# A change to a kernel

A Trainium2 kernel in Tile for eight cores. Each change is traced through the code before it is run; then its result is given, and at the end why.

## The inputs

From the reference program:

~~~python
kernel_name = 'mk_hybrid_d1_jaxref_r8_706317'
~~~

The reference program's inputs, by name, type and shape, before any split over the cores:

~~~text
L0_attn_a_hidden_states: bfloat16 [8, 256, 256]
L0_attn_a_wq: bfloat16 [256, 256]
L0_attn_a_wk: bfloat16 [256, 256]
L0_attn_a_wv: bfloat16 [256, 256]
L0_attn_a_wo: bfloat16 [256, 256]
L0_attn_a_bern_u: bfloat16 [1, 16]
L0_attn_b_wq: bfloat16 [256, 3072]
L0_attn_b_wkv_a: bfloat16 [256, 128]
L0_attn_b_wkv_b: bfloat16 [64, 4096]
L0_attn_b_wo: bfloat16 [2048, 256]
L0_attn_b_kv_norm_scale: bfloat16 [64]
L0_ffn_W_gate: bfloat16 [16, 256]
L0_ffn_W_qkv: bfloat16 [768, 256]
~~~

## The kernel

This version passes the check below. Parts that the changes do not touch are left out, as marked.

~~~python
import ml_dtypes
import numpy as np
from concourse import mybir
F32 = mybir.dt.float32
BF = mybir.dt.bfloat16
H = mybir.dt.float16
U32 = mybir.dt.uint32
ALU = mybir.AluOpType
AX = mybir.AxisListType
AF = mybir.ActivationFunctionType
ALL = ("core_a", "core_b", "hbm")
NEG = -1.0e30
def input_shard_spec():
    return {
        "L0_attn_a_hidden_states": (ALL, None, None),
        "L0_attn_b_wq": (None, ALL),
        "L0_attn_b_wkv_b": (None, ALL),
        "L0_attn_b_wo": (ALL, None),
    }
def _consts():
    p = np.arange(128)
    parts = {}
# ... lines 23 to 26 left out
    parts["mask8"] = np.repeat((p[:, None] // 16 == np.arange(8)[None, :]).astype(np.float32)[:, :, None], 160, 2).reshape(128, 1280)
    m16 = np.zeros((128, 2, 16), np.float32)
    for hg in range(2):
        m16[p, hg, hg * 8 + p // 16] = 1
    parts["m16"] = m16.reshape(128, 32)
    blkm = np.zeros((128, 256), np.float32)
    for h in range(16):
        blkm[h, h * 16:h * 16 + 16] = 1
    parts["blkm"] = blkm
    rk = np.zeros((128, 128), np.float32)
    rk[0:16, 1:] = 1.0 / 128.0
    parts["rk"] = rk
    vb = np.zeros((128, 4, 4, 17), np.float32)
    for j in range(4):
        vb[j * 32:j * 32 + 25, :, j, :] = 1
    parts["vbe"] = vb.reshape(128, 272)
    n1 = sum(v.shape[1] for v in parts.values())
    q = p[:, None]
    k = p[None, :]
    parts["cneg"] = np.where(k > q, NEG, 0.0)
    parts["cnegT"] = np.where(q > k, NEG, 0.0)
    parts["msum"] = (q % 16 == k % 16).astype(np.float32)
    parts["irep"] = np.repeat(np.arange(16), 16)[None, :].repeat(128, 0)
    fb = 1.0 / 10000.0 ** (np.arange(0, 64, 2, dtype=np.float32) / 64)
    angb = np.arange(256, dtype=np.float32)[None, :] * fb[p % 32][:, None]
    angn = np.arange(256, dtype=np.float32)[:, None] * fb[np.arange(64) % 32][None, :]
    tk = np.concatenate([np.cos(angn), np.sin(angn)], 1).reshape(2, 128, 128).transpose(1, 0, 2)
    tabB = np.concatenate([np.cos(angb), np.sin(angb), tk.reshape(128, 256)], 1).astype(np.float16)
    offs, o = {}, 0
    for name, v in parts.items():
        offs[name] = (o, v.shape[1])
        o += v.shape[1]
    return np.concatenate(list(parts.values()), 1).astype(ml_dtypes.bfloat16), offs, n1, tabA.astype(np.float32), tabB
def kernel(tc, ins, outs):
    nc = tc.nc
# ... lines 62 to 67 left out
    with tc.sbuf_pool(name="cst", bufs=1) as cp, tc.sbuf_pool(name="wrk", bufs=2) as wp, tc.psum_pool(name="ps", bufs=1) as pp:
        def ps_sn():
            return pp.tile([128, 512], F32, name="sn", tag="sn", bufs=2)
        def ps_st():
            return pp.tile([128, 512], F32, name="st", tag="st", bufs=2)
        def ps_o():
            return pp.tile([128, 512], F32, name="po", tag="po", bufs=1)
        def ps_mm(dt=F32):
            return pp.tile([128, 512 if dt == F32 else 1024], dt, name="mm", tag="mm", bufs=3)
        mm = nc.tensor.matmul
        V, S, G, T = nc.vector, nc.scalar, nc.gpsimd, nc.tensor
        cb = cp.tile([128, blob.shape[1]], BF, name="cb")
        def C(name):
            o, n = offs[name]
            return cb[:, o:o + n]
        x0 = cp.tile([128, 2, 256], BF, name="x0")
        nc.sync.dma_start(out=x0[:], in_=xin[0].rearrange("(t p) d -> p t d", p=128))
        wraw = {}
        def load_w(name, eng):
            w = ins[name]
            r = w.shape[0] // 128
            t = cp.tile([128, r, 256], BF, name="raw_" + name)
            eng.dma_start(out=t[:], in_=w.rearrange("(t p) d -> p t d", p=128))
            wraw[name] = t
        io = offs["ident"][1]
        nc.scalar.dma_start(out=cb[:, 0:io], in_=cdram[:, 0:io])
        load_w("L0_attn_a_wq", nc.scalar)
        load_w("L0_attn_a_wk", nc.sync)
        nc.scalar.dma_start(out=cb[:, io:n1], in_=cdram[:, io:n1])
        tabA = cp.tile([128, 2, 256], F32, name="tabA")
        nc.scalar.dma_start(out=tabA[:], in_=tdram[:].rearrange("p (a b) -> p a b", a=2))
        load_w("L0_attn_a_wv", nc.sync)
        vbe = cp.tile([128, 4, 4, 17], BF, name="vbe")
        vo = offs["vbe"][0]
        nc.sync.dma_start(out=vbe[:], in_=cdram[:, vo:vo + 272].rearrange("p (a b c) -> p a b c", a=4, b=4))
        bu = cp.tile([16, 1], BF, name="bu")
        nc.sync.dma_start(out=bu[:], in_=ins["L0_attn_a_bern_u"].rearrange("o h -> h o"), allow_slow_non_contiguous=True)
        wqb = cp.tile([128, 2, 384], BF, name="wqb")
        nc.scalar.dma_start(out=wqb[:], in_=ins["L0_attn_b_wq"].rearrange("(t p) d -> p t d", p=128))
        wkvb = cp.tile([64, 512], BF, name="wkvb")
        nc.sync.dma_start(out=wkvb[:], in_=ins["L0_attn_b_wkv_b"][:])
        wob = cp.tile([128, 2, 256], BF, name="wob")
# ... lines 110 to 113 left out
        tabB = cp.tile([128, 3, 256], H, name="tabB")
        nc.scalar.dma_start(out=tabB[:], in_=tbdram[:].rearrange("p (a b) -> p a b", a=3))
        wg_raw = cp.tile([16, 256], BF, name="wg_raw")
        nc.sync.dma_start(out=wg_raw[:], in_=ins["L0_ffn_W_gate"][:])
        wkvx = cp.tile([128, 2, 192], BF, name="wkvx")
        nc.sync.dma_start(out=wkvx[:, :, 0:128], in_=ins["L0_attn_b_wkv_a"].rearrange("(t p) d -> p t d", p=128))
        scl = cp.tile([128, 64], BF, name="scl")
        nc.sync.dma_start(out=scl[:], in_=ins["L0_attn_b_kv_norm_scale"][:].rearrange("(o d) -> o d", o=1).to_broadcast([128, 64]))
        ident = C("ident")
        ident16 = cp.tile([128, 128], H, name="ident16")
        G.tensor_copy(out=ident16[:], in_=ident)
        ident16 = ident16[:]
        ident32 = cp.tile([128, 128], F32, name="ident32")
        G.tensor_copy(out=ident32[:], in_=ident)
        neghalf = cp.tile([128, 1], F32, name="neghalf")
        G.memset(neghalf[:], -0.5)
        vbd = cp.tile([128, 256], H, name="vbd")
        G.memset(vbd[:], 0.0)
        dummy = cp.tile([128, 1], F32, name="dummy")
        S.activation(out=dummy[:], in_=neghalf[:], func=AF.Exp)
        va_m = cp.tile([128, 16, 17], H, name="va_m")
        va_l = cp.tile([128, 16, 17], H, name="va_l")
        G.memset(va_m[:, :, 16:17], 1.0)
        G.memset(va_l[:, :, 16:17], 0.0)
        vbdl = cp.tile([128, 256], H, name="vbdl")
        G.memset(vbdl[:], 0.0)
        def rsqrt(var_ap, eps, scale=None):
            ve = wp.tile([128, 1], F32, name="ve")
            if scale is None:
                V.tensor_scalar(out=ve[:], in0=var_ap, scalar1=eps, scalar2=None, op0=ALU.add)
            else:
                V.tensor_scalar(out=ve[:], in0=var_ap, scalar1=scale, scalar2=eps, op0=ALU.mult, op1=ALU.add)
            rs = wp.tile([128, 1], F32, name="rs", bufs=4)
            G.tensor_tensor(out=rs[:], in0=ve[:], in1=neghalf[:], op=ALU.pow)
            return rs
        def ln_t(x_ap, hi, lo=None, clamp=False):
            st = wp.tile([128, 6], F32, name="bst")
            V.bn_stats(out=st[:], in_=x_ap)
            mv = wp.tile([128, 2], F32, name="bmv")
            V.bn_aggr(out=mv[:], in_=st[:])
            rs = rsqrt(mv[:, 1:2], 1e-5)
            dt = H if lo is None else F32
            h = wp.tile([128, 256], dt, name="hln" if lo is None else "hln32")
            V.tensor_scalar(out=h[:], in0=x_ap, scalar1=mv[:, 0:1], scalar2=rs[:], op0=ALU.subtract, op1=ALU.mult)
            if clamp:
                V.tensor_scalar(out=h[:], in0=h[:], scalar1=-10000.0, scalar2=10000.0, op0=ALU.max, op1=ALU.min)
            tp = ps_mm(dt)
            for i in range(2):
                T.transpose(tp[:, i * 128:i * 128 + 128], h[:, i * 128:i * 128 + 128], ident16 if lo is None else ident32[:])
            src = tp[:, 0:256].rearrange("p (a b) -> p a b", a=2)
            if lo is None:
                V.tensor_copy(out=hi, in_=src)
            else:
                S.copy(out=hi, in_=src)
                V.tensor_tensor(out=lo, in0=src, in1=hi, op=ALU.subtract)
        def transpose_w(raw, nrow, dst, eng):
            for half in range(2):
                for r0 in range(0, nrow, 4):
                    n = min(4, nrow - r0)
                    tp = ps_mm(BF)
                    for r in range(n):
                        T.transpose(tp[:, r * 128:r * 128 + 128], raw[:, r0 + r, half * 128:half * 128 + 128], ident)
                    if eng == "v":
                        V.tensor_copy(out=dst[:, half, r0 * 128:(r0 + n) * 128], in_=tp[:, 0:n * 128])
                    else:
                        S.copy(out=dst[:, half, r0 * 128:(r0 + n) * 128], in_=tp[:, 0:n * 128])
        def rot_cols(dst, src, n, d2, eng):
            s4 = src.rearrange("p a (n d) -> p a n d", n=n)
            d4 = dst.rearrange("p a (n d) -> p a n d", n=n)
            eng.tensor_scalar(out=d4[:, :, :, 0:d2], in0=s4[:, :, :, d2:2 * d2], scalar1=-1.0, scalar2=None, op0=ALU.mult)
            eng.tensor_copy(out=d4[:, :, :, d2:2 * d2], in_=s4[:, :, :, 0:d2])
        hT = cp.tile([128, 2, 256], H, name="hTa")
        hTl = cp.tile([128, 2, 256], H, name="hTal")
        wqT = cp.tile([128, 2, 256], BF, name="wqT")
        wqR = cp.tile([128, 2, 256], BF, name="wqR")
        wkT = cp.tile([128, 2, 256], BF, name="wkT")
        wkR = cp.tile([128, 2, 256], BF, name="wkR")
        wvT = cp.tile([128, 2, 256], BF, name="wvT")
# ... lines 192 to 197 left out
        transpose_w(wraw["L0_attn_a_wv"], 2, wvT, "s")
        def proj(ps, w):
            for hg in range(2):
                for half in range(2):
                    for x in (hT, hTl):
                        mm(ps[:, hg * 256:hg * 256 + 256], lhsT=w[:, half, hg * 128:hg * 128 + 128], rhs=x[:, half, :], start=half == 0 and x is hT, stop=half == 1 and x is hTl)
        pk, pkr, pq, pqr = ps_st(), ps_st(), ps_sn(), ps_sn()
# ... lines 205 to 208 left out
        ka = wp.tile([128, 2, 160], F32, name="ka", bufs=1)
        kb = wp.tile([128, 2, 160], F32, name="kb", bufs=1)
        kr = cp.tile([128, 2, 160], H, name="kr")
        krl = cp.tile([128, 2, 160], H, name="krl")
# ... lines 213 to 216 left out
        V.tensor_tensor(out=ka[:], in0=ka[:], in1=kb[:], op=ALU.add)
        S.copy(out=kr[:], in_=ka[:])
        V.tensor_tensor(out=krl[:], in0=ka[:], in1=kr[:], op=ALU.subtract)
        qa = wp.tile([128, 2, 256], F32, name="qa", bufs=1)
        qb = wp.tile([128, 2, 256], F32, name="qb", bufs=1)
        qr = cp.tile([128, 2, 256], H, name="qr")
        qrl = cp.tile([128, 2, 256], H, name="qrl")
        V.tensor_tensor(out=qa[:], in0=pq[:].rearrange("p (a b) -> p a b", a=2), in1=tabA[:, 0, None, :].to_broadcast([128, 2, 256]), op=ALU.mult)
        V.tensor_tensor(out=qb[:], in0=pqr[:].rearrange("p (a b) -> p a b", a=2), in1=tabA[:, 1, None, :].to_broadcast([128, 2, 256]), op=ALU.mult)
        V.tensor_tensor(out=qa[:], in0=qa[:], in1=qb[:], op=ALU.add)
        S.copy(out=qr[:], in_=qa[:])
        V.tensor_tensor(out=qrl[:], in0=qa[:], in1=qr[:], op=ALU.subtract)
        kbd = cp.tile([128, 2, 8, 160], H, name="kbd")
        kbe = cp.tile([128, 2, 8, 32], H, name="kbe")
        kbdl = cp.tile([128, 2, 8, 160], H, name="kbdl")
        kbel = cp.tile([128, 2, 8, 32], H, name="kbel")
        m8 = C("mask8").rearrange("p (a b) -> p a b", a=8)
        for hg in range(2):
# ... lines 235 to 239 left out
        for half in range(2):
            for x in (hT, hTl):
                mm(pv[:, 0:256], lhsT=x[:, half, 128:256], rhs=wvT[:, half, :], start=half == 0 and x is hT, stop=False)
        hTe = cp.tile([128, 2, 2, 128], H, name="hTe")
        pe = ps_mm()
        for half in range(2):
# ... lines 246 to 248 left out
        for half in range(2):
            for i, x in enumerate((hT, hTl)):
                mm(pe[0:16, 256:512], lhsT=x[:, half, 128:129].to_broadcast([128, 16]), rhs=wvT[:, half, :], start=half == 0 and i == 0, stop=half == 1 and i == 1)
        vb32 = wp.tile([128, 4, 4, 16], F32, name="vb32", bufs=1)
        vbh = cp.tile([128, 4, 4, 17], H, name="vbh")
        vbl = cp.tile([128, 4, 4, 17], H, name="vbl")
        V.tensor_tensor(out=vb32[:], in0=pe[:, 0:256].rearrange("p (a b c) -> p a b c", a=4, b=4), in1=vbe[:, :, :, 0:16], op=ALU.mult)
        G.tensor_copy(out=vbh[:, :, :, 16:17], in_=vbe[:, :, :, 16:17])
        G.memset(vbl[:, :, :, 16:17], 0.0)
        S.copy(out=vbh[:, :, :, 0:16], in_=vb32[:])
        V.tensor_tensor(out=vbl[:, :, :, 0:16], in0=vb32[:], in1=vbh[:, :, :, 0:16], op=ALU.subtract)
        q255 = cp.tile([128, 2, 2, 16], H, name="q255")
# ... lines 261 to 263 left out
        for hg in range(2):
# ... lines 265 to 267 left out
        nm255 = cp.tile([16, 1], F32, name="nm255")
        V.tensor_reduce(out=nm255[:], in_=p255[0:16, 0:153], axis=AX.X, op=ALU.max, negate=True)
        nb255 = cp.tile([16, 1], F32, name="nb255")
        V.tensor_scalar(out=nb255[:], in0=nm255[:], scalar1=0.25, scalar2=None, op0=ALU.mult)
        e255 = cp.tile([16, 160], F32, name="e255")
        z255 = cp.tile([16, 1], F32, name="z255")
        S.activation(out=e255[:, 0:153], in_=p255[0:16, 0:153], func=AF.Exp, bias=nb255[:], scale=0.25, accum_out=z255[:])
        sws = cp.tile([16, 4], F32, name="sws")
        V.reduce_sum(out=sws[:, 0:1], in_=e255[:, 1:128], axis=AX.X)
        V.tensor_scalar(out=sws[:, 1:2], in0=z255[:], scalar1=1e-6, scalar2=None, op0=ALU.mult)
        V.scalar_tensor_tensor(out=sws[:, 2:3], in0=sws[:, 0:1], scalar=1.0 / 127.0, in1=sws[:, 1:2], op0=ALU.mult, op1=ALU.add)
        V.reciprocal(out=sws[:, 3:4], in_=sws[:, 2:3])
        pb = cp.tile([16, 2], F32, name="pb")
        V.tensor_scalar(out=pb[:, 0:1], in0=e255[:, 0:1], scalar1=sws[:, 3:4], scalar2=1.0, op0=ALU.mult, op1=ALU.min)
        V.tensor_tensor(out=pb[:, 1:2], in0=pb[:, 0:1], in1=bu[:], op=ALU.is_gt)
        vb255 = wp.tile([16, 256], F32, name="vb255", bufs=1)
        V.scalar_tensor_tensor(out=vb255[:], in0=pe[0:16, 256:512], scalar=pb[:, 1:2], in1=C("blkm")[0:16, :], op0=ALU.mult, op1=ALU.mult)
        V.tensor_copy(out=vbd[0:16, :], in_=vb255[:])
        V.tensor_tensor(out=vbdl[0:16, :], in0=vb255[:], in1=vbd[0:16, :], op=ALU.subtract)
# ... lines 287 to 289 left out
        S.copy(out=va_m[:, :, 0:16], in_=pv3)
        V.tensor_tensor(out=va_l[:, :, 0:16], in0=pv3, in1=va_m[:, :, 0:16], op=ALU.subtract)
        woT = cp.tile([128, 2, 256], BF, name="woT")
        x1 = [cp.tile([128, 256], F32, name=f"x1_{t}") for t in range(2)]
        def normalise(po, dt, name):
            o3 = po[:, 0:272].rearrange("p (a b) -> p a b", a=16)
            rec = wp.tile([128, 16], F32, name="rec")
            V.reciprocal(out=rec[:], in_=o3[:, :, 16])
            y = wp.tile([128, 256], dt, name=name)
            V.tensor_tensor(out=y[:].rearrange("p (a b) -> p a b", a=16), in0=o3[:, :, 0:16], in1=rec[:, :, None].to_broadcast([128, 16, 16]), op=ALU.mult)
            return y
        def attn_a(qt):
            po = ps_o()
            for hg in range(2):
                nm = wp.tile([128, 8], BF, name="nmA", bufs=3)
                qs = qr[:, hg, qt * 128:qt * 128 + 128]
                ql = qrl[:, hg, qt * 128:qt * 128 + 128]
                for a, b in ((0, 3), (3, 6), (6, 8)):
                    sn = ps_sn()
                    n = (b - a) * 153
                    mm(sn[:, 0:n], lhsT=qs, rhs=kbd[:, hg, a:b, 0:153], start=True, stop=True)
                    V.tensor_reduce(out=nm[:, a:b], in_=sn[:, 0:n].rearrange("p (a b) -> p a b", b=153), axis=AX.X, op=ALU.max, negate=True)
                nme = wp.tile([128, 8, 32], BF, name="nme")
                G.tensor_copy(out=nme[:], in_=nm[:, :, None].to_broadcast([128, 8, 32]))
                ste = ps_st()
                for e in range(2):
                    o = ste[:, e * 128:e * 128 + 128]
                    ke = kbe[:, hg, 4 * e:4 * e + 4, :].rearrange("p a b -> p (a b)")
                    mm(o, lhsT=ke, rhs=qs, start=True, stop=False)
                    mm(o, lhsT=ke, rhs=ql, start=False, stop=False)
                    mm(o, lhsT=kbel[:, hg, 4 * e:4 * e + 4, :].rearrange("p a b -> p (a b)"), rhs=qs, start=False, stop=False)
                    mm(o, lhsT=nme[:, 4 * e:4 * e + 4, :].rearrange("p a b -> p (a b)"), rhs=ident, start=False, stop=True)
                pte = wp.tile([128, 256], H, name="pte", bufs=3)
                S.activation(out=pte[:], in_=ste[:, 0:256], func=AF.Exp, scale=0.25)
                for e in range(2):
                    st = ps_st()
                    for i in range(4):
                        j = 4 * e + i
                        o = st[:, i * 128:i * 128 + 128]
                        mm(o, lhsT=kbd[:, hg, j, 0:128], rhs=qs, start=True, stop=False)
                        mm(o, lhsT=kbd[:, hg, j, 0:128], rhs=ql, start=False, stop=False)
                        mm(o, lhsT=kbdl[:, hg, j, 0:128], rhs=qs, start=False, stop=False)
                        mm(o, lhsT=nm[:, j:j + 1].to_broadcast([128, 128]), rhs=ident, start=False, stop=True)
                    pt = wp.tile([128, 512], H, name="pt", bufs=6)
                    S.activation(out=pt[:], in_=st[:], func=AF.Exp, scale=0.25)
                    g = 2 * hg + e
                    mm(po[:, g * 68:g * 68 + 68], lhsT=pte[:, e * 128:e * 128 + 128], rhs=vbh[:, g].rearrange("p a b -> p (a b)"), start=True, stop=False, skip_group_check=True)
                    mm(po[:, g * 68:g * 68 + 68], lhsT=pte[:, e * 128:e * 128 + 128], rhs=vbl[:, g].rearrange("p a b -> p (a b)"), start=False, stop=False, skip_group_check=True)
                    for i in range(4):
                        h = 8 * hg + 4 * e + i
                        mm(po[:, h * 17:h * 17 + 17], lhsT=pt[:, i * 128:i * 128 + 128], rhs=va_m[:, h, :], start=False, stop=False, skip_group_check=True)
                        mm(po[:, h * 17:h * 17 + 17], lhsT=pt[:, i * 128:i * 128 + 128], rhs=va_l[:, h, :], start=False, stop=i == 3, skip_group_check=True)
            y = normalise(po, F32, "ya")
            tp = ps_mm()
            for i in range(2):
                T.transpose(tp[:, i * 128:i * 128 + 128], y[:, i * 128:i * 128 + 128], ident32[:])
            yT = wp.tile([128, 256], H, name="yTa")
            yTl = wp.tile([128, 256], H, name="yTal")
            S.copy(out=yT[:], in_=tp[:, 0:256])
            V.tensor_tensor(out=yTl[:], in0=tp[:, 0:256], in1=yT[:], op=ALU.subtract)
            pw = ps_mm()
            for i in range(2):
                mm(pw[:, 0:256], lhsT=yT[:, i * 128:i * 128 + 128], rhs=woT[:, i, :], start=i == 0, stop=False)
                mm(pw[:, 0:256], lhsT=yTl[:, i * 128:i * 128 + 128], rhs=woT[:, i, :], start=False, stop=i == 1)
            V.tensor_tensor(out=x1[qt][:], in0=pw[:, 0:256], in1=x0[:, qt, :], op=ALU.add)
        wfT = cp.tile([128, 2, 768], BF, name="wfT")
        wgT = cp.tile([128, 2, 16], BF, name="wgT")
        gp = cp.tile([128, 1024], H, name="gp")
        gall = cp.tile([128, 8, 1024], H, name="gall")
        def prep_gather():
            wqn = cp.tile([128, 2, 256], BF, name="wqn")
            for h in range(2):
                tp = ps_mm(BF)
                for half in range(2):
                    T.transpose(tp[:, half * 128:half * 128 + 128], wqb[:, half, h * 192:h * 192 + 128], ident)
                S.copy(out=wqn[:, h, :], in_=tp[:, 0:256])
            wkn = cp.tile([128, 4, 64], BF, name="wkn")
            tp = ps_mm(BF)
            for i in range(4):
                T.transpose(tp[:, i * 64:i * 64 + 64], wkvb[0:64, i * 128:i * 128 + 128], ident[0:64, 0:64])
            S.copy(out=wkn[:].rearrange("p a b -> p (a b)"), in_=tp[:, 0:256])
            wvz = cp.tile([128, 2, 128], BF, name="wvz")
            G.memset(wvz[:], 0.0)
# ... lines 373 to 381 left out
            S.copy(out=gp[:, 0:256], in_=pa[:, 0:256])
            S.copy(out=gp[:, 768:1024], in_=pa[:, 256:512])
            w4 = wqb[:].rearrange("p a (n d) -> p a n d", n=2)
            pe4 = gp[:, 256:512].rearrange("p (a n d) -> p a n d", a=2, n=2)
            ro4 = gp[:, 512:768].rearrange("p (a n d) -> p a n d", a=2, n=2)
            for half in range(2):
                G.tensor_copy(out=pe4[:, half], in_=w4[:, half, :, 128:192])
                G.tensor_copy(out=ro4[:, half, :, 32:64], in_=w4[:, half, :, 128:160])
                G.tensor_scalar(out=ro4[:, half, :, 0:32], in0=w4[:, half, :, 160:192], scalar1=-1.0, scalar2=None, op0=ALU.mult)
            with tc.collective(replica_groups=[list(range(8))], shared_outs=[gall[:]], sems=1) as cc:
                (recv,) = cc.sems
                n = cc.remote_dma_broadcast_einops(gall[:], gp[:], remote_sem=recv, repeat="R p f -> S p R f")
                cc.wait_inc(recv, 16, acquire=[gall[:]])
            G.tensor_scalar(out=wkvx[:, :, 128:160], in0=wkvx[:, :, 96:128], scalar1=-1.0, scalar2=None, op0=ALU.mult)
            G.tensor_copy(out=wkvx[:, :, 160:192], in_=wkvx[:, :, 64:96])
        prep_gather()
        attn_a_done = []
        transpose_w(wraw["L0_attn_a_wo"], 2, woT, "s")
        attn_a(0)
        transpose_w(wraw["L0_ffn_W_qkv"], 6, wfT, "s")
        tpg = ps_mm(BF)
        for half in range(2):
            T.transpose(tpg[:, half * 16:half * 16 + 16], wg_raw[0:16, half * 128:half * 128 + 128], ident[0:16, 0:16])
        S.copy(out=wgT[:].rearrange("p a b -> p (a b)"), in_=tpg[:, 0:32])
        attn_a(1)
        cneg = C("cneg")
        cnegT = C("cnegT")
        cn4 = cneg[:, None, :].to_broadcast([128, 4, 128])
        cn2 = cneg[:, None, :].to_broadcast([128, 2, 128])
        cnT4 = cnegT[:, None, :].to_broadcast([128, 4, 128])
        def scores(t, quad, q_of, kn_of, kt_of, scale):
            nm = wp.tile([128, 4], BF, name="nmF", bufs=4)
            hs = [quad * 4 + i for i in range(4)]
            if t == 0:
                sn = ps_sn()
                kn_of(sn, hs, 0)
                mm(sn[:], lhsT=ident, rhs=cn4, start=False, stop=True, skip_group_check=True)
                V.tensor_reduce(out=nm[:], in_=sn[:].rearrange("p (a b) -> p a b", a=4), axis=AX.X, op=ALU.max, negate=True)
            else:
                for i in range(2):
                    sn = ps_sn()
                    kn_of(sn, hs[2 * i:2 * i + 2], 1)
                    mm(sn[:].rearrange("p (a b) -> p a b", a=2)[:, :, 128:256], lhsT=ident, rhs=cn2, start=False, stop=True, skip_group_check=True)
                    V.tensor_reduce(out=nm[:, 2 * i:2 * i + 2], in_=sn[:].rearrange("p (a b) -> p a b", a=2), axis=AX.X, op=ALU.max, negate=True)
            pts = []
            for kt in range(t + 1):
                st = ps_st()
                if kt == t:
                    mm(st[:], lhsT=ident, rhs=cnT4, start=True, stop=False, skip_group_check=True)
                for i, h in enumerate(hs):
                    o = st[:, i * 128:i * 128 + 128]
                    mm(o, lhsT=kt_of(h, kt), rhs=q_of(h), start=kt != t, stop=False, skip_group_check=True)
                    mm(o, lhsT=nm[:, i:i + 1].to_broadcast([128, 128]), rhs=ident, start=False, stop=True, skip_group_check=True)
                pt = wp.tile([128, 512], H, name="pt", bufs=6)
                S.activation(out=pt[:], in_=st[:], func=AF.Exp, scale=scale)
                pts.append(pt)
            return pts
        def make_ffn(tag):
            kf = cp.tile([128, 8, 256], H, name="kf" + tag)
            va = [cp.tile([128, 17], H, name=f"vf{tag}{t}") for t in range(2)]
            for t in range(2):
                G.memset(va[t][:, 16:17], 1.0)
            def run(t, xt, xo):
                hf = wp.tile([128, 2, 128], H, name="hf")
                hfl = wp.tile([128, 2, 128], H, name="hfl")
                ln_t(xt[:], hf[:], hfl[:])
                terms = (hf, hfl) if tag == "a" else (hf,)
                pq = ps_mm()
                for half in range(2):
                    for i, x in enumerate((hf, hfl)):
                        mm(pq[:, 256:272], lhsT=x[:, half, :], rhs=wgT[:, half, :], start=half == 0 and i == 0, stop=half == 1 and i == 1)
                pkv = ps_mm()
                for b in range(4):
                    for half in range(2):
                        for x in terms:
                            mm(pkv[:, b * 128:b * 128 + 128], lhsT=wfT[:, half, 256 + b * 128:384 + b * 128], rhs=x[:, half, :], start=half == 0 and x is hf, stop=half == 1 and x is terms[-1])
                lg = wp.tile([128, 16], F32, name="lg")
                V.tensor_copy(out=lg[:], in_=pq[:, 256:272])
                mx8 = wp.tile([128, 8], F32, name="mx8")
                V.max(out=mx8[:], in_=lg[:])
                ix8 = wp.tile([128, 8], U32, name="ix8")
                V.max_index(out=ix8[:], in_max=mx8[:], in_values=lg[:])
                ixf = wp.tile([128, 1], F32, name="ixf")
                V.tensor_copy(out=ixf[:], in_=ix8[:, 0:1])
                ind = wp.tile([128, 256], BF, name="ind")
                V.tensor_scalar(out=ind[:], in0=C("irep"), scalar1=ixf[:], scalar2=None, op0=ALU.is_equal)
                tpi = ps_mm(BF)
                for i in range(2):
                    T.transpose(tpi[:, i * 128:i * 128 + 128], ind[:, i * 128:i * 128 + 128], ident)
                indT = wp.tile([128, 256], BF, name="indT")
                S.copy(out=indT[:], in_=tpi[:, 0:256])
                sel = wp.tile([128, 2, 256], H, name="sel")
                V.tensor_tensor(out=sel[:], in0=pkv[:].rearrange("p (a b) -> p a b", a=2), in1=indT[:, None, :].to_broadcast([128, 2, 256]), op=ALU.mult)
                for hg in range(2):
                    for half in range(2):
                        for x in terms:
                            mm(pq[:, hg * 128:hg * 128 + 128], lhsT=wfT[:, half, hg * 128:hg * 128 + 128], rhs=x[:, half, :], start=half == 0 and x is hf, stop=half == 1 and x is terms[-1])
                qf = wp.tile([128, 2, 128], H, name="qf")
                S.copy(out=qf[:].rearrange("p a b -> p (a b)"), in_=pq[:, 0:256])
                pk = ps_mm()
                for hg in range(2):
                    mm(pk[:, 0:128], lhsT=C("msum"), rhs=sel[:, 0, hg * 128:hg * 128 + 128], start=hg == 0, stop=hg == 1)
                for hg in range(2):
                    mm(pk[:, 128:144], lhsT=sel[:, 1, hg * 128:hg * 128 + 128], rhs=C("msum")[:, 0:16], start=hg == 0, stop=hg == 1)
                kre = wp.tile([128, 128], H, name="kre")
                S.copy(out=kre[:], in_=pk[:, 0:128])
                V.tensor_tensor(out=kf[:, :, t * 128:t * 128 + 128], in0=kre[:, None, :].to_broadcast([128, 8, 128]), in1=m8[:, :, 0:128], op=ALU.mult)
                nmx = wp.tile([128, 1], F32, name="nmx")
                V.tensor_scalar(out=nmx[:], in0=mx8[:, 0:1], scalar1=-1.0, scalar2=None, op0=ALU.mult)
                eg = wp.tile([128, 16], F32, name="eg")
                sg = wp.tile([128, 1], F32, name="sg")
                S.activation(out=eg[:], in_=lg[:], func=AF.Exp, bias=nmx[:], accum_out=sg[:])
                t1 = wp.tile([128, 1], F32, name="t1")
                V.reciprocal(out=t1[:], in_=sg[:])
                S.activation(out=va[t][:, 0:16], in_=pk[:, 128:144], func=AF.Copy, scale=t1[:])
                def kn_of(sn, hs, tt):
                    hg, j = hs[0] // 8, hs[0] % 8
                    n = 128 * (tt + 1)
                    mm(sn[:], lhsT=qf[:, hg, :], rhs=kf[:, j:j + len(hs), 0:n], start=True, stop=False, skip_group_check=True)
                po = ps_o()
                for quad in range(4):
                    pts = scores(t, quad, lambda h: qf[:, h // 8, :], kn_of, lambda h, kt: kf[:, h % 8, kt * 128:kt * 128 + 128], 0.25)
                    for i in range(4):
                        h = quad * 4 + i
                        for kt in range(t + 1):
                            mm(po[:, h * 17:h * 17 + 17], lhsT=pts[kt][:, i * 128:i * 128 + 128], rhs=va[kt][:], start=kt == 0, stop=kt == t)
                y = normalise(po, F32, "yf")
                V.tensor_tensor(out=xo, in0=y[:], in1=xt[:], op=ALU.add)
            return run
        ffn1 = make_ffn("a")
        x2 = [cp.tile([128, 256], F32, name=f"x2_{t}") for t in range(2)]
        x3 = [cp.tile([128, 256], F32, name=f"x3_{t}") for t in range(2)]
        fin = [cp.tile([128, 256], BF, name=f"fin_{t}") for t in range(2)]
        kTb = cp.tile([128, 2, 256], H, name="kTb")
        knat = [cp.tile([128, 193], H, name=f"knat{t}") for t in range(2)]
        for t in range(2):
            G.memset(knat[t][:, 192:193], 1.0)
        SB = 192.0 ** -0.5
        def attn_b(t, xt, xo):
            hb = wp.tile([128, 2, 128], H, name="hb")
            ln_t(xt[:], hb[:])
            pk = ps_mm()
            for half in range(2):
                mm(pk[:, 0:192], lhsT=hb[:, half, :], rhs=wkvx[:, half, :], start=half == 0, stop=half == 1)
            sq = wp.tile([128, 64], F32, name="sq")
            ss = wp.tile([128, 1], F32, name="ss")
# ... lines 528 to 532 left out
            tmp = wp.tile([128, 128], F32, name="tmpk")
# ... lines 534 to 539 left out
            qe = wp.tile([128, 8, 128], H, name="qe")
            qo = wp.tile([128, 8, 128], H, name="qo")
# ... lines 542 to 544 left out
            for p0 in (0, 4):
                p_abs, p_pe, p_ro = ps_mm(), ps_mm(), ps_mm()
                for dst, off in ((p_pe, 256), (p_ro, 512), (p_abs, 0)):
                    for i in range(4):
                        for half in range(2):
                            c = off + half * 128
                            mm(dst[:, i * 128:i * 128 + 128], lhsT=gall[:, p0 + i, c:c + 128], rhs=hb[:, half, :], start=half == 0, stop=half == 1)
                pes = wp.tile([128, 4, 128], H, name="pes")
                ros = wp.tile([128, 4, 128], H, name="ros")
                S.copy(out=pes[:].rearrange("p a b -> p (a b)"), in_=p_pe[:])
                S.copy(out=ros[:].rearrange("p a b -> p (a b)"), in_=p_ro[:])
                a3 = p_abs[:].rearrange("p (a b) -> p a b", a=4)
                S.copy(out=qo[0:64, p0:p0 + 4, :], in_=a3[0:64])
                S.copy(out=qe[64:128, p0:p0 + 4, :], in_=a3[64:128])
                V.tensor_tensor(out=pes[:], in0=pes[:], in1=tabB[:, 0, None, ts].to_broadcast([128, 4, 128]), op=ALU.mult)
                V.tensor_tensor(out=ros[:], in0=ros[:], in1=tabB[:, 1, None, ts].to_broadcast([128, 4, 128]), op=ALU.mult)
                V.tensor_tensor(out=qe[0:64, p0:p0 + 4, :], in0=pes[0:64], in1=ros[0:64], op=ALU.add)
                V.tensor_tensor(out=qo[64:128, p0:p0 + 4, :], in0=pes[64:128], in1=ros[64:128], op=ALU.add)
            def q_of(h):
                return (qe if h % 2 == 0 else qo)[:, h // 2, :]
            def kn_of(sn, hs, tt):
                n = 128 * (tt + 1)
                for i, h in enumerate(hs):
                    mm(sn[:, i * n:i * n + n], lhsT=q_of(h), rhs=kTb[:, h % 2, 0:n], start=i == 0, stop=False, skip_group_check=True)
            cT = wp.tile([128, 8, 128], H, name="cT")
            for quad in range(4):
                pts = scores(t, quad, q_of, kn_of, lambda h, kt: kTb[:, h % 2, kt * 128:kt * 128 + 128], SB)
                po = ps_o()
                for i in range(4):
                    for kt in range(t + 1):
                        mm(po[:, i * 65:i * 65 + 65], lhsT=pts[kt][:, i * 128:i * 128 + 128], rhs=knat[kt][:, 128:193], start=kt == 0, stop=kt == t)
                o3 = po[:, 0:260].rearrange("p (a b) -> p a b", a=4)
                rec = wp.tile([128, 4], F32, name="recb")
                V.reciprocal(out=rec[:], in_=o3[:, :, 64])
                cx = wp.tile([128, 4, 64], H, name="cx")
                V.tensor_tensor(out=cx[:], in0=o3[:, :, 0:64], in1=rec[:, :, None].to_broadcast([128, 4, 64]), op=ALU.mult)
                tp = ps_mm(H)
                c2 = cx[:].rearrange("p a b -> p (a b)")
                for i in range(2):
                    T.transpose(tp[:, i * 128:i * 128 + 128], c2[:, i * 128:i * 128 + 128], ident16)
                S.copy(out=cT[:, quad * 2:quad * 2 + 2, :], in_=tp[:, 0:256].rearrange("p (a b) -> p a b", a=2))
            pacc = ps_mm()
            for p in range(8):
                mm(pacc[:, 0:256], lhsT=cT[:, p, :], rhs=gall[:, p, 768:1024], start=p == 0, stop=p == 7)
            V.tensor_tensor(out=xo, in0=pacc[:, 0:256], in1=xt[:], op=ALU.add)
        ffn2 = make_ffn("b")
        every = [cp.tile([128, 8, 256], BF, name=f"every{t}") for t in range(2)]
        def emit(t):
            with tc.collective(replica_groups=[list(range(8))], shared_outs=[every[t][:]], sems=1) as cc:
                (recv,) = cc.sems
                cc.remote_dma_broadcast_einops(every[t][:], fin[t][:], remote_sem=recv, repeat="R p f -> S p R f")
                cc.wait_inc(recv, 16, acquire=[every[t][:]])
            o = out[:, t * 128:t * 128 + 128, :].rearrange("b p d -> p b d")
            nc.sync.dma_start(out=o[0:64], in_=every[t][0:64])
            nc.scalar.dma_start(out=o[64:128], in_=every[t][64:128])
# ... lines 600 to 608 left out
~~~

## The check

Each version is built for the chip and then run in the instruction-level simulator with its race detector on. The run must end, and the outputs must be finite and agree with the reference within bounds. A version can fail by a data race, a semaphore race, a deadlock, NaN or inf, wrong values, a read of memory that it has not written, or a refusal by the build. The simulator fills memory that was never written with NaN and refuses most reads of bytes that still belong to an earlier tile. Tile gives a tile its slot at its first write; tiles of one tag take their slots in the order in which the code first writes them, while other ready work may be reordered; a deadlock over slots is found when the kernel is built.

## Change 1, to the kernel above

~~~diff
--- before.py
+++ after.py
@@ -44,8 +44,8 @@
     q = p[:, None]
     k = p[None, :]
     parts["cneg"] = np.where(k > q, NEG, 0.0)
-    parts["cnegT"] = np.where(q > k, NEG, 0.0)
-    parts["msum"] = (q % 16 == k % 16).astype(np.float32)
+    parts["msum4"] = ((q % 16 == k % 32) & (k % 32 < 16)).astype(np.float32)
+    parts["k1"] = (q[:, 0:1] % 32 == 16).astype(np.float32)
     parts["irep"] = np.repeat(np.arange(16), 16)[None, :].repeat(128, 0)
     fb = 1.0 / 10000.0 ** (np.arange(0, 64, 2, dtype=np.float32) / 64)
     angb = np.arange(256, dtype=np.float32)[None, :] * fb[p % 32][:, None]
@@ -73,7 +73,9 @@
         def ps_o():
             return pp.tile([128, 512], F32, name="po", tag="po", bufs=1)
         def ps_mm(dt=F32):
-            return pp.tile([128, 512 if dt == F32 else 1024], dt, name="mm", tag="mm", bufs=3)
+            return pp.tile([128, 512 if dt == F32 else 1024], dt, name="mm", tag="mm", bufs=2)
+        def ps_q():
+            return pp.tile([128, 512], F32, name="pqf", tag="pqf", bufs=1)
         mm = nc.tensor.matmul
         V, S, G, T = nc.vector, nc.scalar, nc.gpsimd, nc.tensor
         cb = cp.tile([128, blob.shape[1]], BF, name="cb")
@@ -330,7 +332,7 @@
                         mm(o, lhsT=kbd[:, hg, j, 0:128], rhs=ql, start=False, stop=False)
                         mm(o, lhsT=kbdl[:, hg, j, 0:128], rhs=qs, start=False, stop=False)
                         mm(o, lhsT=nm[:, j:j + 1].to_broadcast([128, 128]), rhs=ident, start=False, stop=True)
-                    pt = wp.tile([128, 512], H, name="pt", bufs=6)
+                    pt = wp.tile([128, 512], H, name="pt", bufs=8)
                     S.activation(out=pt[:], in_=st[:], func=AF.Exp, scale=0.25)
                     g = 2 * hg + e
                     mm(po[:, g * 68:g * 68 + 68], lhsT=pte[:, e * 128:e * 128 + 128], rhs=vbh[:, g].rearrange("p a b -> p (a b)"), start=True, stop=False, skip_group_check=True)
@@ -352,7 +354,9 @@
                 mm(pw[:, 0:256], lhsT=yT[:, i * 128:i * 128 + 128], rhs=woT[:, i, :], start=i == 0, stop=False)
                 mm(pw[:, 0:256], lhsT=yTl[:, i * 128:i * 128 + 128], rhs=woT[:, i, :], start=False, stop=i == 1)
             V.tensor_tensor(out=x1[qt][:], in0=pw[:, 0:256], in1=x0[:, qt, :], op=ALU.add)
-        wfT = cp.tile([128, 2, 768], BF, name="wfT")
+        wfT = cp.tile([128, 2, 512], BF, name="wfT")
+        wq4 = cp.tile([128, 2, 4, 128], BF, name="wq4")
+        G.memset(wq4[:], 0.0)
         wgT = cp.tile([128, 2, 16], BF, name="wgT")
         gp = cp.tile([128, 1024], H, name="gp")
         gall = cp.tile([128, 8, 1024], H, name="gall")
@@ -398,46 +402,46 @@
         attn_a_done = []
         transpose_w(wraw["L0_attn_a_wo"], 2, woT, "s")
         attn_a(0)
-        transpose_w(wraw["L0_ffn_W_qkv"], 6, wfT, "s")
+        for half in range(2):
+            tp = ps_mm(BF)
+            for r in range(2):
+                T.transpose(tp[:, r * 128:r * 128 + 128], wraw["L0_ffn_W_qkv"][:, r, half * 128:half * 128 + 128], ident)
+            S.copy(out=wq4[:, half].rearrange("p g (j d) -> p g j d", j=4)[:, :, :, 0:16], in_=tp[:, 0:256].rearrange("p (g j d) -> p g j d", g=4, j=4))
+        transpose_w(wraw["L0_ffn_W_qkv"][:, 2:6, :], 4, wfT, "s")
         tpg = ps_mm(BF)
         for half in range(2):
             T.transpose(tpg[:, half * 16:half * 16 + 16], wg_raw[0:16, half * 128:half * 128 + 128], ident[0:16, 0:16])
         S.copy(out=wgT[:].rearrange("p a b -> p (a b)"), in_=tpg[:, 0:32])
         attn_a(1)
         cneg = C("cneg")
-        cnegT = C("cnegT")
         cn4 = cneg[:, None, :].to_broadcast([128, 4, 128])
         cn2 = cneg[:, None, :].to_broadcast([128, 2, 128])
-        cnT4 = cnegT[:, None, :].to_broadcast([128, 4, 128])
-        def scores(t, quad, q_of, kn_of, kt_of, scale):
-            nm = wp.tile([128, 4], BF, name="nmF", bufs=4)
-            hs = [quad * 4 + i for i in range(4)]
-            if t == 0:
+        def row_max(t, lhs, rhs, per_head, nm_out):
+            n, k = (4, 128) if t == 0 else (2, 256)
+            for i0 in range(0, 4, n):
                 sn = ps_sn()
-                kn_of(sn, hs, 0)
-                mm(sn[:], lhsT=ident, rhs=cn4, start=False, stop=True, skip_group_check=True)
-                V.tensor_reduce(out=nm[:], in_=sn[:].rearrange("p (a b) -> p a b", a=4), axis=AX.X, op=ALU.max, negate=True)
-            else:
-                for i in range(2):
-                    sn = ps_sn()
-                    kn_of(sn, hs[2 * i:2 * i + 2], 1)
-                    mm(sn[:].rearrange("p (a b) -> p a b", a=2)[:, :, 128:256], lhsT=ident, rhs=cn2, start=False, stop=True, skip_group_check=True)
-                    V.tensor_reduce(out=nm[:, 2 * i:2 * i + 2], in_=sn[:].rearrange("p (a b) -> p a b", a=2), axis=AX.X, op=ALU.max, negate=True)
-            pts = []
-            for kt in range(t + 1):
-                st = ps_st()
-                if kt == t:
-                    mm(st[:], lhsT=ident, rhs=cnT4, start=True, stop=False, skip_group_check=True)
-                for i, h in enumerate(hs):
-                    o = st[:, i * 128:i * 128 + 128]
-                    mm(o, lhsT=kt_of(h, kt), rhs=q_of(h), start=kt != t, stop=False, skip_group_check=True)
-                    mm(o, lhsT=nm[:, i:i + 1].to_broadcast([128, 128]), rhs=ident, start=False, stop=True, skip_group_check=True)
-                pt = wp.tile([128, 512], H, name="pt", bufs=6)
-                S.activation(out=pt[:], in_=st[:], func=AF.Exp, scale=scale)
-                pts.append(pt)
-            return pts
+                if per_head:
+                    for i in range(n):
+                        mm(sn[:, i * k:i * k + k], lhsT=lhs(i0 + i), rhs=rhs(i0 + i, 1), start=i == 0, stop=False, skip_group_check=True)
+                else:
+                    mm(sn[:], lhsT=lhs(i0), rhs=rhs(i0, n), start=True, stop=False, skip_group_check=True)
+                s3 = sn[:].rearrange("p (a b) -> p a b", a=n)
+                mm(s3[:, :, k - 128:k], lhsT=ident, rhs=cn4 if n == 4 else cn2, start=False, stop=True, skip_group_check=True)
+                V.tensor_reduce(out=nm_out(i0, n), in_=s3, axis=AX.X, op=ALU.max, negate=True)
+        def exp_t(st, scale, diag):
+            pt = wp.tile([128, 512], H, name="pt", bufs=8)
+            S.activation(out=pt[:], in_=st[:], func=AF.Exp, scale=scale)
+            if diag:
+                G.affine_select(out=pt[:], in_=pt[:], pattern=[[0, 4], [1, 128]], compare_op=ALU.is_ge, fill=0.0, base=0, channel_multiplier=-1)
+            return pt
+        nmp = [cp.tile([128, 4, 4, 32], H, name=f"nmp{t}") for t in range(2)]
+        for t in range(2):
+            G.memset(nmp[t][:], 0.0)
+        k1 = cp.tile([128, 1], F32, name="k1")
+        G.tensor_copy(out=k1[:], in_=C("k1"))
         def make_ffn(tag):
-            kf = cp.tile([128, 8, 256], H, name="kf" + tag)
+            kf = cp.tile([128, 4, 256], H, name="kf" + tag)
+            G.memset(kf[:], 0.0)
             va = [cp.tile([128, 17], H, name=f"vf{tag}{t}") for t in range(2)]
             for t in range(2):
                 G.memset(va[t][:, 16:17], 1.0)
@@ -446,21 +450,20 @@
                 hfl = wp.tile([128, 2, 128], H, name="hfl")
                 ln_t(xt[:], hf[:], hfl[:])
                 terms = (hf, hfl) if tag == "a" else (hf,)
-                pq = ps_mm()
+                pg = ps_mm()
                 for half in range(2):
                     for i, x in enumerate((hf, hfl)):
-                        mm(pq[:, 256:272], lhsT=x[:, half, :], rhs=wgT[:, half, :], start=half == 0 and i == 0, stop=half == 1 and i == 1)
+                        mm(pg[:, 0:16], lhsT=x[:, half, :], rhs=wgT[:, half, :], start=half == 0 and i == 0, stop=half == 1 and i == 1)
                 pkv = ps_mm()
                 for b in range(4):
                     for half in range(2):
                         for x in terms:
-                            mm(pkv[:, b * 128:b * 128 + 128], lhsT=wfT[:, half, 256 + b * 128:384 + b * 128], rhs=x[:, half, :], start=half == 0 and x is hf, stop=half == 1 and x is terms[-1])
-                lg = wp.tile([128, 16], F32, name="lg")
-                V.tensor_copy(out=lg[:], in_=pq[:, 256:272])
+                            mm(pkv[:, b * 128:b * 128 + 128], lhsT=wfT[:, half, b * 128:b * 128 + 128], rhs=x[:, half, :], start=half == 0 and x is hf, stop=half == 1 and x is terms[-1])
+                lg = pg[:, 0:16]
                 mx8 = wp.tile([128, 8], F32, name="mx8")
-                V.max(out=mx8[:], in_=lg[:])
+                V.max(out=mx8[:], in_=lg)
                 ix8 = wp.tile([128, 8], U32, name="ix8")
-                V.max_index(out=ix8[:], in_max=mx8[:], in_values=lg[:])
+                V.max_index(out=ix8[:], in_max=mx8[:], in_values=lg)
                 ixf = wp.tile([128, 1], F32, name="ixf")
                 V.tensor_copy(out=ixf[:], in_=ix8[:, 0:1])
                 ind = wp.tile([128, 256], BF, name="ind")
@@ -472,39 +475,48 @@
                 S.copy(out=indT[:], in_=tpi[:, 0:256])
                 sel = wp.tile([128, 2, 256], H, name="sel")
                 V.tensor_tensor(out=sel[:], in0=pkv[:].rearrange("p (a b) -> p a b", a=2), in1=indT[:, None, :].to_broadcast([128, 2, 256]), op=ALU.mult)
-                for hg in range(2):
+                pq = ps_q()
+                for g in range(4):
                     for half in range(2):
                         for x in terms:
-                            mm(pq[:, hg * 128:hg * 128 + 128], lhsT=wfT[:, half, hg * 128:hg * 128 + 128], rhs=x[:, half, :], start=half == 0 and x is hf, stop=half == 1 and x is terms[-1])
-                qf = wp.tile([128, 2, 128], H, name="qf")
-                S.copy(out=qf[:].rearrange("p a b -> p (a b)"), in_=pq[:, 0:256])
+                            mm(pq[:, g * 128:g * 128 + 128], lhsT=wq4[:, half, g, :], rhs=x[:, half, :], start=g == 0 and half == 0 and x is hf, stop=False, skip_group_check=True)
+                q4 = wp.tile([128, 4, 128], H, name="q4")
+                S.copy(out=q4[:].rearrange("p a b -> p (a b)"), in_=pq[:])
                 pk = ps_mm()
                 for hg in range(2):
-                    mm(pk[:, 0:128], lhsT=C("msum"), rhs=sel[:, 0, hg * 128:hg * 128 + 128], start=hg == 0, stop=hg == 1)
+                    mm(pk[:, 0:128], lhsT=C("msum4"), rhs=sel[:, 0, hg * 128:hg * 128 + 128], start=hg == 0, stop=hg == 1)
                 for hg in range(2):
-                    mm(pk[:, 128:144], lhsT=sel[:, 1, hg * 128:hg * 128 + 128], rhs=C("msum")[:, 0:16], start=hg == 0, stop=hg == 1)
-                kre = wp.tile([128, 128], H, name="kre")
-                S.copy(out=kre[:], in_=pk[:, 0:128])
-                V.tensor_tensor(out=kf[:, :, t * 128:t * 128 + 128], in0=kre[:, None, :].to_broadcast([128, 8, 128]), in1=m8[:, :, 0:128], op=ALU.mult)
+                    mm(pk[:, 128:144], lhsT=sel[:, 1, hg * 128:hg * 128 + 128], rhs=C("msum4")[:, 0:16], start=hg == 0, stop=hg == 1)
+                for j in range(4):
+                    r = slice(32 * j, 32 * j + 32)
+                    if j % 2 == 0:
+                        S.activation(out=kf[r, j, t * 128:t * 128 + 128], in_=pk[r, 0:128], func=AF.Identity, bias=k1[r, :])
+                    else:
+                        V.tensor_scalar(out=kf[r, j, t * 128:t * 128 + 128], in0=pk[r, 0:128], scalar1=k1[r, :], scalar2=None, op0=ALU.add)
                 nmx = wp.tile([128, 1], F32, name="nmx")
                 V.tensor_scalar(out=nmx[:], in0=mx8[:, 0:1], scalar1=-1.0, scalar2=None, op0=ALU.mult)
                 eg = wp.tile([128, 16], F32, name="eg")
                 sg = wp.tile([128, 1], F32, name="sg")
-                S.activation(out=eg[:], in_=lg[:], func=AF.Exp, bias=nmx[:], accum_out=sg[:])
+                S.activation(out=eg[:], in_=lg, func=AF.Exp, bias=nmx[:], accum_out=sg[:])
                 t1 = wp.tile([128, 1], F32, name="t1")
                 V.reciprocal(out=t1[:], in_=sg[:])
                 S.activation(out=va[t][:, 0:16], in_=pk[:, 128:144], func=AF.Copy, scale=t1[:])
-                def kn_of(sn, hs, tt):
-                    hg, j = hs[0] // 8, hs[0] % 8
-                    n = 128 * (tt + 1)
-                    mm(sn[:], lhsT=qf[:, hg, :], rhs=kf[:, j:j + len(hs), 0:n], start=True, stop=False, skip_group_check=True)
+                for g in range(4):
+                    row_max(t, lambda i: q4[:, g, :], lambda i, n: kf[:, i:i + n, 0:128 * (t + 1)], False, lambda i, n: nmp[t][:, g, i:i + n, 16])
+                    mm(pq[:, g * 128:g * 128 + 128], lhsT=nmp[t][:, g].rearrange("p a b -> p (a b)"), rhs=ident16, start=False, stop=g == 3, skip_group_check=True)
+                qm = wp.tile([128, 4, 128], H, name="qm")
+                S.copy(out=qm[:].rearrange("p a b -> p (a b)"), in_=pq[:])
                 po = ps_o()
-                for quad in range(4):
-                    pts = scores(t, quad, lambda h: qf[:, h // 8, :], kn_of, lambda h, kt: kf[:, h % 8, kt * 128:kt * 128 + 128], 0.25)
-                    for i in range(4):
-                        h = quad * 4 + i
+                for j in range(4):
+                    pts = []
+                    for kt in range(t + 1):
+                        st = ps_st()
+                        mm(st[:], lhsT=kf[:, j, kt * 128:kt * 128 + 128], rhs=qm[:].rearrange("p a b -> p (a b)"), start=True, stop=True)
+                        pts.append(exp_t(st, 0.25, kt == t))
+                    for g in range(4):
+                        h = 4 * g + j
                         for kt in range(t + 1):
-                            mm(po[:, h * 17:h * 17 + 17], lhsT=pts[kt][:, i * 128:i * 128 + 128], rhs=va[kt][:], start=kt == 0, stop=kt == t)
+                            mm(po[:, h * 17:h * 17 + 17], lhsT=pts[kt][:, g * 128:g * 128 + 128], rhs=va[kt][:], start=kt == 0, stop=kt == t)
                 y = normalise(po, F32, "yf")
                 V.tensor_tensor(out=xo, in0=y[:], in1=xt[:], op=ALU.add)
             return run
@@ -560,29 +572,31 @@
                 V.tensor_tensor(out=ros[:], in0=ros[:], in1=tabB[:, 1, None, ts].to_broadcast([128, 4, 128]), op=ALU.mult)
                 V.tensor_tensor(out=qe[0:64, p0:p0 + 4, :], in0=pes[0:64], in1=ros[0:64], op=ALU.add)
                 V.tensor_tensor(out=qo[64:128, p0:p0 + 4, :], in0=pes[64:128], in1=ros[64:128], op=ALU.add)
-            def q_of(h):
-                return (qe if h % 2 == 0 else qo)[:, h // 2, :]
-            def kn_of(sn, hs, tt):
-                n = 128 * (tt + 1)
-                for i, h in enumerate(hs):
-                    mm(sn[:, i * n:i * n + n], lhsT=q_of(h), rhs=kTb[:, h % 2, 0:n], start=i == 0, stop=False, skip_group_check=True)
             cT = wp.tile([128, 8, 128], H, name="cT")
-            for quad in range(4):
-                pts = scores(t, quad, q_of, kn_of, lambda h, kt: kTb[:, h % 2, kt * 128:kt * 128 + 128], SB)
-                po = ps_o()
+            for p0 in (0, 4):
+                cx = wp.tile([128, 4, 2, 64], H, name="cx")
+                for e, qq in enumerate((qe, qo)):
+                    nm = wp.tile([128, 4], BF, name="nmB", bufs=4)
+                    row_max(t, lambda i: qq[:, p0 + i, :], lambda i, n: kTb[:, e, 0:128 * (t + 1)], True, lambda i, n: nm[:, i:i + n])
+                    pts = []
+                    for kt in range(t + 1):
+                        st = ps_st()
+                        mm(st[:], lhsT=kTb[:, e, kt * 128:kt * 128 + 128], rhs=qq[:, p0:p0 + 4, :].rearrange("p a b -> p (a b)"), start=True, stop=False, skip_group_check=True)
+                        for i in range(4):
+                            mm(st[:, i * 128:i * 128 + 128], lhsT=nm[:, i:i + 1].to_broadcast([128, 128]), rhs=ident, start=False, stop=True, skip_group_check=True)
+                        pts.append(exp_t(st, SB, kt == t))
+                    po = ps_o()
+                    for i in range(4):
+                        for kt in range(t + 1):
+                            mm(po[:, i * 65:i * 65 + 65], lhsT=pts[kt][:, i * 128:i * 128 + 128], rhs=knat[kt][:, 128:193], start=kt == 0, stop=kt == t)
+                    o3 = po[:, 0:260].rearrange("p (a b) -> p a b", a=4)
+                    rec = wp.tile([128, 4], F32, name="recb")
+                    V.reciprocal(out=rec[:], in_=o3[:, :, 64])
+                    V.tensor_tensor(out=cx[:, :, e, :], in0=o3[:, :, 0:64], in1=rec[:, :, None].to_broadcast([128, 4, 64]), op=ALU.mult)
+                tp = ps_mm(H)
                 for i in range(4):
-                    for kt in range(t + 1):
-                        mm(po[:, i * 65:i * 65 + 65], lhsT=pts[kt][:, i * 128:i * 128 + 128], rhs=knat[kt][:, 128:193], start=kt == 0, stop=kt == t)
-                o3 = po[:, 0:260].rearrange("p (a b) -> p a b", a=4)
-                rec = wp.tile([128, 4], F32, name="recb")
-                V.reciprocal(out=rec[:], in_=o3[:, :, 64])
-                cx = wp.tile([128, 4, 64], H, name="cx")
-                V.tensor_tensor(out=cx[:], in0=o3[:, :, 0:64], in1=rec[:, :, None].to_broadcast([128, 4, 64]), op=ALU.mult)
-                tp = ps_mm(H)
-                c2 = cx[:].rearrange("p a b -> p (a b)")
-                for i in range(2):
-                    T.transpose(tp[:, i * 128:i * 128 + 128], c2[:, i * 128:i * 128 + 128], ident16)
-                S.copy(out=cT[:, quad * 2:quad * 2 + 2, :], in_=tp[:, 0:256].rearrange("p (a b) -> p a b", a=2))
+                    T.transpose(tp[:, i * 128:i * 128 + 128], cx[:, i].rearrange("p a b -> p (a b)"), ident16)
+                S.copy(out=cT[:, p0:p0 + 4, :], in_=tp[:, 0:512].rearrange("p (a b) -> p a b", a=4))
             pacc = ps_mm()
             for p in range(8):
                 mm(pacc[:, 0:256], lhsT=cT[:, p, :], rhs=gall[:, p, 768:1024], start=p == 0, stop=p == 7)
~~~

### Trace

1. Hunks, in order.
 - `_consts`: `cnegT` and `msum` go; `msum4` (128 columns) and `k1` (1 column) arrive, both behind `n1`; `irep` moves to an odd column.
 - PSUM: tag `mm` goes from 3 slots to 2, and a new tag `pqf` has 1.
 - `pt` goes from 6 to 8 slots.
 - `wfT` shrinks to 512 columns; a zeroed `wq4` [128,2,4,128] holds the query weights padded to 32 rows per head.
 - `scores` becomes `row_max` and `exp_t`; the causal mask is now applied after exp by `G.affine_select`. New tiles are `nmp` and `k1`.
 - `make_ffn`: `kf` has 4 blocks and is zeroed, `lg` stays in PSUM, `pq` is in `pqf`, and the negated maxima are added into `pq`.
 - `attn_b`: heads are processed by parity, with `cx` as [128,4,2,64].

2. Constants. `msum4[q,k]` is 1 where k%32 < 16 and q%16 == k%32. So row m of `pk[:, 0:128]` holds the key sum for m%32 in 0..15 and zero for 16..31, four times over. Columns 0:16 equal the old `msum` columns, so the value product is unchanged. `k1` is 1 at rows 16, 48, 80 and 112. `irep` at an odd bf16 column starts on a multiple of 2 bytes; the Trainium skill's SBUF page asks only for element alignment, so this is legal and costs at most a perf mode. The load of the columns behind `n1` is in left-out lines; `offs` is computed from the same dictionary.

3. Banks: sn 2 + st 2 + po 1 + mm 2 + pqf 1 = 8, and each tile is 2 KiB. The Trainium skill's PSUM page gives 8 banks, so the pool fits exactly. SBUF: `kf` loses 4 KiB over the two instances, while `pt` gains 2, `nmp` 2, `wq4` 2 and `q4`/`qm` about 3, less `wfT`'s 1, plus 1 for `cx`. Net growth is small.

4. Do two `mm` slots deadlock in `make_ffn`? First writes are ordered tp (of `ln_t`), `pg`, `pkv`, `tpi`, `pk`. Take slots A and B, with `pg` in A and `pkv` in B. `tpi` needs one of them. B is read by `sel`, which needs `indT`, which needs `tpi`, so B cannot come first. A is read by `V.max`, `V.max_index` and the `eg` activation. `eg` needs `nmx`, and `nmx` needs only `mx8`. Nothing there touches `tpi` or `pk`, although `eg` is written further down than `S.copy(out=indT...)`. Ready work may be reordered, so `nmx` and `eg` go ahead and release A. Then `tpi` takes A, and `pk` takes whichever slot is freed. There is no cycle in the data, but it would be one under strict code order on ScalarE.

5. Same question in `attn_b`: `p_abs, p_pe, p_ro` are three tiles on two slots. First writes are in the order p_pe, p_ro, p_abs. `p_abs` waits for `S.copy(out=pes...)`, which needs only p_pe's eight matmuls. That copy also stands before the copies of `p_abs` on ScalarE. On the second trip p_pe takes the slot left by p_ro, and so on. This one closes even in code order.

6. Same question in the prologue. `pv` stays open (`stop=False`) until `vbd` is available; `pe = ps_mm()` lives until `vb255`, which needs `p255`. If both `pv` and `p255` were `mm` tiles, three would be live together and nothing could free one. The lines that allocate `pv` and `p255` are left out, so this stays open. The `mm` uses in `prep_gather` and in the middle of `attn_b` are partly left out too.

7. Query weights. `tp` column g*64 + j*16 + d goes to `wq4[:, half, g, 32j + d]`, so head 4g+j lies in quadrant j of group g. Rows 16..31 of each quadrant come from the memset and are zero. `transpose_w` on `[:, 2:6, :]` with nrow 4 fills `wfT` 0:512, and the `pkv` slices b*128 drop the 256 offset to match.

8. `pq` accumulation. Only the g=0, half=0, `hf` matmul has start; it clears the whole bank's bits. Groups 1..3 then find clear bits, overwrite, and accumulate. `S.copy` into `q4` reads the open sum; the PSUM page allows a synchronised read in mid-group. Then `nmp` is added with start=False onto set bits. Each of those matmuls depends on `row_max`, which depends on `q4`, so it cannot overtake that read. `pqf` has one slot: the next run's `pq` waits for this run's `qm` copy, which does not need the next run.

9. Values at t=0, g=0. `row_max` makes one trip (n=4, k=128): `sn` is 512 wide, and `q4` row 32j+16 is zero, so the ones row adds nothing. The maxima land in `nmp[0][:, 0, 0:4, 16]`. The matmul with `ident16` transposes them: row 32j+16 gets the negated maximum of head j. `qm` then holds q in rows 0..15 and the shift in row 16. `kf[:, j]` is nonzero only in quadrant j, with one in row 16, so `st` is q·k minus max. At t=1 there are two trips, i0=0 and 2, with k=256 and the mask on columns 128:256. Last g=3, i0=2 writes `nmp[1][:, 3, 2:4, 16]`. The fp16 shift is the same for all keys of a query, so its rounding cancels in the normalisation.

10. Writers before readers: `kf` and `nmp` are fully memset; columns 128:256 of `kf` are rewritten before t=1 reads them; `k1` is copied before `run`. Quadrant writes start at 0, 32, 64 and 96, with `k1[r, :]` on the same partitions.

11. Mask after exp. `affine_select` keeps elements where query − key >= 0, the complement of the old `q > k` in key-by-query layout. It works on SBUF, legal for GpSimd, only when kt == t. Can a future key overflow fp16 before it is replaced? That needs a scaled excess above about 11 over the causal maximum. The weights' size is not shown; the layer-normed inputs make it unlikely but do not exclude it.

12. PSUM `lg`: `V.max_index` takes `mx8` from SBUF and `lg` from PSUM, so just one PSUM tensor. `eg` on ScalarE may read PSUM.

13. `attn_b` output: pair p0+i, parity e goes to `cx[:, i, e, :]`; its transpose has rows e*64+d, going to `cT[:, p0+i]`. Before, heads 2p and 2p+1 formed the same 128 rows. `st` starts once over all 512 columns, then each slice adds its shift. In the FFN `po`, head 4g+j uses `pts[kt]` column block g, and each head runs its kt pair before the next start.

14. Weighing. No printed line gives a certain fault. The riskiest possibility is a slot cycle on the two `mm` banks, which the build would find first; in the FFN the independent `eg` read of `pg` closes it, while the prologue's allocations are unseen. Second comes overflow before the mask. The riskiest new access is the accumulation of `nmp` into `pq`, closed by the single start at `g == 0` and the dependence through `q4`. The forecast is a pass.

Verdict before the run: it passes the check (chance of passing: 73 in 100).

### Result

The version produced NaN or inf.

~~~text
concourse.bass_interp.WorkerFailure: Worker process crashed during simulation: 1 (exit code 1), 3 (exit code 1), 4 (exit code 1), 6 (exit code 1), 7 (exit code 1), 8 (exit code 1)
Worker 1 raised bass_rust.NonfiniteError: pt_941 has 68 nonfinite elements, 0.103759765625%
(The other workers' errors are in this exception's `raised`, and on stderr.)
~~~

## Trying a fix

Step 11 found it. `pt_941` has 68 nonfinite elements of 65536, the printed 0.103759765625%. `exp_t` writes the fp16 `pt` before `G.affine_select` replaces future keys. The mask must enter `st` before exp, in both the FFN and `attn_b`; the transpose of `cneg` supplies it without restoring `cnegT`.

~~~diff
--- before.py
+++ after.py
@@ -417,4 +417,5 @@
         cn4 = cneg[:, None, :].to_broadcast([128, 4, 128])
         cn2 = cneg[:, None, :].to_broadcast([128, 2, 128])
+        id4 = ident[:, None, :].to_broadcast([128, 4, 128])
         def row_max(t, lhs, rhs, per_head, nm_out):
             n, k = (4, 128) if t == 0 else (2, 256)
@@ -429,9 +430,7 @@
                 mm(s3[:, :, k - 128:k], lhsT=ident, rhs=cn4 if n == 4 else cn2, start=False, stop=True, skip_group_check=True)
                 V.tensor_reduce(out=nm_out(i0, n), in_=s3, axis=AX.X, op=ALU.max, negate=True)
-        def exp_t(st, scale, diag):
+        def exp_t(st, scale):
             pt = wp.tile([128, 512], H, name="pt", bufs=8)
             S.activation(out=pt[:], in_=st[:], func=AF.Exp, scale=scale)
-            if diag:
-                G.affine_select(out=pt[:], in_=pt[:], pattern=[[0, 4], [1, 128]], compare_op=ALU.is_ge, fill=0.0, base=0, channel_multiplier=-1)
             return pt
         nmp = [cp.tile([128, 4, 4, 32], H, name=f"nmp{t}") for t in range(2)]
@@ -512,6 +511,8 @@
                     for kt in range(t + 1):
                         st = ps_st()
-                        mm(st[:], lhsT=kf[:, j, kt * 128:kt * 128 + 128], rhs=qm[:].rearrange("p a b -> p (a b)"), start=True, stop=True)
-                        pts.append(exp_t(st, 0.25, kt == t))
+                        if kt == t:
+                            mm(st[:], lhsT=cneg, rhs=id4, start=True, stop=False, skip_group_check=True)
+                        mm(st[:], lhsT=kf[:, j, kt * 128:kt * 128 + 128], rhs=qm[:].rearrange("p a b -> p (a b)"), start=kt != t, stop=True, skip_group_check=True)
+                        pts.append(exp_t(st, 0.25))
                     for g in range(4):
                         h = 4 * g + j
@@ -582,8 +583,10 @@
                     for kt in range(t + 1):
                         st = ps_st()
-                        mm(st[:], lhsT=kTb[:, e, kt * 128:kt * 128 + 128], rhs=qq[:, p0:p0 + 4, :].rearrange("p a b -> p (a b)"), start=True, stop=False, skip_group_check=True)
+                        if kt == t:
+                            mm(st[:], lhsT=cneg, rhs=id4, start=True, stop=False, skip_group_check=True)
+                        mm(st[:], lhsT=kTb[:, e, kt * 128:kt * 128 + 128], rhs=qq[:, p0:p0 + 4, :].rearrange("p a b -> p (a b)"), start=kt != t, stop=False, skip_group_check=True)
                         for i in range(4):
                             mm(st[:, i * 128:i * 128 + 128], lhsT=nm[:, i:i + 1].to_broadcast([128, 128]), rhs=ident, start=False, stop=True, skip_group_check=True)
-                        pts.append(exp_t(st, SB, kt == t))
+                        pts.append(exp_t(st, SB))
                     po = ps_o()
                     for i in range(4):
~~~

With `cneg` stationary and `id4` moving, each 128-column block of `st` receives NEG where key exceeds query, so those exponentials become zero. Kept scores stay near or below zero after the shift. One matmul per diagonal tile is added, with no new tile or bank; the 512 columns fit one bank. The remaining risk is a hidden value error in the padded query layout or parity loop, both of which the trace follows without finding a fault. Chance of passing: 86 in 100.

The patched version passed the check.

The patched version passed; it was not run on a chip. The patch cures the fault: future keys are masked in `st` before exp. The pass does not show which diagonal call overflowed, and neither the FFN hunk nor the `attn_b` hunk was tested alone. "The mask must enter `st` before exp" is too strong: a bound on the scores ahead of the exp would also serve. It gives up the select after exp, a part of the change.

## Why change 1 failed

The rule that decides the case is that a nonfinite value in `pt` ends the run when a later instruction reads it, even where that instruction would overwrite it, as the select does here; the message names `pt`. `row_max` bounds only keys at or before the query, so a future key's scaled excess may pass about 11.09 (ln 65504). Before the change, `mm(st[:], lhsT=ident, rhs=cnT4, ...)` protected these lines.

On a chip (not run) only the checker objects, since the select replaces every future-key element before a matmul reads it.

The trace in hindsight. Step 11 reached the fault and let it go. It gave the right threshold of about 11, then answered that "the layer-normed inputs make it unlikely". That was assumed: the scores come after projections by weights, and no printed line bounds a query's product with a future key by its causal maximum. Query 0 of the tile at t=0 has the weakest bound, since its maximum is its own single score while 127 future keys are exponentiated against it.

Step 14 then ranked a slot cycle on the two `mm` banks above this. The patched version keeps `bufs=2` for `mm` and builds, so the cycles considered in steps 4 and 6 are not there. Step 4's reading that `eg` can release its slot before `tpi` agrees with that result.

To carry over. When a causal mask moves from before an exp to after it, check whether the subtracted maximum still bounds every element the exp sees, masked ones included, against the range of the output's dtype.
